# A change to a kernel

A Trainium2 kernel in raw Bass. Each change is traced through the code before it is run; then its result is given, and at the end why.

## The inputs

The reference program's inputs, by name, type and shape:

~~~text
L0_attn_a_x: float32 [16, 512, 128]
L0_attn_a_w_in: float32 [384, 128]
L0_attn_a_b_in: float32 [384]
L0_attn_a_w_out: float32 [128, 128]
L0_attn_a_b_out: float32 [128]
L0_attn_b_Wqkv: float32 [384, 128]
L0_attn_b_Wo: float32 [128, 128]
L0_attn_b_log_xi: float32 [16]
L0_attn_b_pi_gate_logit: float32 [16]
L0_attn_b_e_gate_logit: float32 [16]
L0_ffn_gate_w: float32 [16, 128]
L0_ffn_Wg: float32 [16, 256, 128]
L0_ffn_Wu: float32 [16, 256, 128]
L0_ffn_Wd: float32 [16, 128, 256]
L0_ffn_Ws_g: float32 [256, 128]
L0_ffn_Ws_u: float32 [256, 128]
L0_ffn_Ws_d: float32 [128, 256]
~~~

## The kernel

This version passes the check below. Parts that the changes do not touch are left out, as marked.

~~~python
from contextlib import ExitStack
import math
import numpy as np
import concourse.bass as bass
from concourse import mybir
F32 = mybir.dt.float32
BF16 = mybir.dt.bfloat16
U32 = mybir.dt.uint32
I32 = mybir.dt.int32
ALU = mybir.AluOpType
ACT = mybir.ActivationFunctionType
AX = mybir.AxisListType
P = 128
B, N, D = 16, 512, 128
H, DH = 16, 8
# ... lines 16 to 19 left out
MASKED = -1.0e30
STRIDE_A, SEG_A = 4, 64
SLOT = 64
DECAY_AT, MAX_AT = 6 * DH, 6 * DH + 3
ROWS1, ROWS2 = MAX_AT, MAX_AT + 3
ANGLE_STEPS = (15, 22)
POSITIONS = 1 + DH // 2
POOL_SETUP = {True: 37, False: 35}
SCALE = 1.0 / math.sqrt(DH)
def need(eng, sem, value):
    if isinstance(value, int) and value <= 0:
        return
    eng.wait_ge(sem, value)
def need_apart(eng, sem, value, least):
    if isinstance(value, int):
        return need(eng, sem, value)
    at = eng.to_reg(value)
    eng.wait_ge(sem, least)
    eng.wait_ge(sem, at)
class Count:
    def __init__(self, sem, per_turn):
        self.sem, self.per_turn = sem, per_turn
    def turn(self, i):
        self.base, self.n = self.per_turn * i, 0
# ... lines 44 to 46 left out
    def wait(self, eng):
        eng.wait_ge(self.sem, self.base + self.n)
    def wait_apart(self, eng):
        need_apart(eng, self.sem, self.base + self.n, self.n)
    def end(self, what):
        assert self.n == self.per_turn, (what, self.n, self.per_turn)
def live(m, count):
    return not isinstance(m, int) or 0 <= m < count
def pipeline(eng, body, count, peel, drain):
    for n in range(peel):
        body(n, n % 2, n // 2)
    with eng.Fori(peel // 2, count // 2) as j:
        body(2 * j, 0, j)
        body(2 * j + 1, 1, j)
    for n in range(count, count + drain):
        body(n, n % 2, n // 2)
def moe_block(nc, tag, src, dst, xn_dram, gate_w, w_exp, w_sh, wd_sh):
# ... lines 64 to 68 left out
    HALF = B // 2
    xn_rows = xn_dram.rearrange("b n d -> (b n) d")
    dst_rows = dst.rearrange("b n d -> (b n) d")
    with ExitStack() as ctx:
        def sb(name, shape, dt=F32):
            return ctx.enter_context(nc.sbuf_tensor(f"{tag}_{name}", shape, dt))
        def sem(name):
            return ctx.enter_context(nc.semaphore(f"{tag}_{name}"))
# ... lines 77 to 98 left out
        rows = sb("rows", [P, 2, N])
# ... lines 100 to 154 left out
        def wait_h(eng, n, j):
            if isinstance(n, int) and n < EARLY:
# ... lines 157 to 159 left out
        def wait_y(eng, n):
            if isinstance(n, int) and n < EARLY:
# ... lines 162 to 173 left out
        def _(sp):
            def load_x(b, s):
                sp.dma_start(xr[:, bass.ds(b * T, T), :],
# ... lines 177 to 186 left out
            def norm_step(n, s, half):
                if live(n + 2, B):
                    sp.wait_ge(x_loaded[s], 16 * (half + 1))
# ... lines 190 to 196 left out
            def expert_load(n, s, half):
# ... lines 198 to 206 left out
            def beside_step(n, q, s):
                if not isinstance(n, int) or n + 2 < B:
# ... lines 209 to 211 left out
                if not isinstance(n, int) or n > HALF:
                    store_xn(n - 1, 1 - s)
                if not isinstance(n, int) or q > EARLY:
# ... lines 215 to 235 left out
        def _(pool):
            nc.gpsimd.memset(ident[:], 0.0).then_inc(pool_setup, 1)
            nc.gpsimd.memset(expo[:], -0.5).then_inc(pool_setup, 1)
            nc.gpsimd.iota(roff_i[:], [[0, 1]], base=0, channel_multiplier=1).then_inc(pool_setup, 1)
            pool.wait_ge(pool_setup, 3)
            nc.gpsimd.affine_select(out=ident[:], in_=ident[:], compare_op=ALU.not_equal, fill=1.0, base=0,
                                    pattern=[[-1, P]], channel_multiplier=1).then_inc(pool_setup, 1)
            def rstd_step(n, s, half):
# ... lines 244 to 259 left out
            def indices(e, k):
                return bass.IndirectOffsetOnAxis(ap=tokens[:, e * PAIRS + k:e * PAIRS + k + 1], axis=0)
# ... lines 262 to 298 left out
        def _(act):
            def copy_xnT(n, s, bank):
                act.wait_ge(turned, n + 1)
                need(act, logits_done, n - 1)
                nc.scalar.activation(xnT[:, s, :], ps[:, bank, :], ACT.Copy).then_inc(xnT_ready, 1)
            def copy_logits(m, bank):
                act.wait_ge(logits_done, m + 1)
                nc.scalar.activation(lg[:, bass.ds(m * T, T), :],
                                     ps[:, bank, 0:T * E].rearrange("p (t e) -> p t e", e=E), ACT.Copy)\
                    .then_inc(logits_read, 1)
            def norm_step(n, s, half):
# ... lines 310 to 313 left out
            def exp_half(g):
                act.wait_ge(shifted, g + 1)
                part = lg[:, g * HALF * T:(g + 1) * HALF * T, :]
                nc.scalar.activation(part, part, ACT.Exp).then_inc(exped, 1)
# ... lines 318 to 338 left out
            def beside_step(n, q, s):
                shared_step(q, s, False)
                if not isinstance(n, int) or n > HALF:
                    copy_xnT(n - 1, 1 - s, 1)
                if not isinstance(n, int) or n > HALF + 1:
# ... lines 344 to 364 left out
            def expert_step(n, s, last_expert=False):
                for u in range(UNITS):
                    act.wait_ge(e_gu, UNITS * n + u + 1)
                    if isinstance(n, int) and n == 0 and u < 2:
# ... lines 369 to 383 left out
        def _(pe):
            pe.wait_ge(pool_setup, 4)
            pe.wait_ge(consts_loaded, 48)
            def turn(n, s, bank):
                pe.wait_ge(xn_ready, n + 1)
                for t in range(T):
                    last = nc.tensor.transpose(ps[:, bank, t * P:(t + 1) * P], xn[:, s, t, :], ident[:])
                last.then_inc(turned, 1)
            def logits(m, ms, bank):
                pe.wait_ge(xnT_ready, m + 1)
                for t in range(T):
                    last = nc.tensor.matmul(ps[:, bank, t * E:(t + 1) * E], xnT[:, ms, t * P:(t + 1) * P],
                                            gw[:], start=True, stop=True)
                last.then_inc(logits_done, 1)
            def norm_step(n, s, half):
# ... lines 399 to 448 left out
            def beside_step(n, q, s):
                shared_step(q, s, isinstance(n, int) and n == HALF)
                if not isinstance(n, int) or n > HALF:
                    turn_beside(n - 1, 1 - s)
                if not isinstance(n, int) or n > HALF + 1:
# ... lines 454 to 520 left out
        def _(dve):
            chain = Count(vchain, 2 * T)
            def measure(n, s):
                chain.turn(n)
                dve.wait_ge(x_loaded[s], 8 * (n - s) + 16)
                for t in range(T):
                    chain.add(nc.vector.bn_stats(stats[:, s, t, :], xr[:, bass.ds(n * T + t, 1), :]
# ... lines 528 to 534 left out
            def norm(m, ms):
# ... lines 536 to 538 left out
                for t in range(T):
                    last = nc.vector.tensor_scalar(xn[:, ms, t, :], xr[:, bass.ds(m * T + t, 1), :]
# ... lines 541 to 544 left out
            def norm_step(n, s, half):
# ... lines 546 to 549 left out
            at = [0]
            def link(ins):
                ins.then_inc(router_chain, 1)
                at[0] += 1
                dve.wait_ge(router_chain, at[0])
            def softmax(g):
                part = slice(g * HALF * T, (g + 1) * HALF * T)
                dve.wait_ge(logits_read, (g + 1) * HALF)
                link(nc.vector.tensor_reduce(red[:, part], lg[:, part, :], AX.X, ALU.max))
                nc.vector.tensor_tensor(lg[:, part, :], lg[:, part, :],
                                        red[:, part].unsqueeze(2).to_broadcast([P, HALF * T, E]), ALU.subtract)\
                    .then_inc(shifted, 1)
                dve.wait_ge(exped, g + 1)
                link(nc.vector.tensor_reduce(red[:, part], lg[:, part, :], AX.X, ALU.add))
                link(nc.vector.reciprocal(red[:, part], red[:, part]))
                nc.vector.tensor_tensor(
                    pr[:, g, :, :].rearrange("p t (b e) -> p b t e", e=E),
                    lg[:, part, :].rearrange("p (b t) e -> p b t e", t=T),
                    red[:, part].rearrange("p (b t) -> p b t", t=T).unsqueeze(3).to_broadcast([P, HALF, T, E]),
                    ALU.mult).then_inc(probs_ready, 1)
            def take_rows(g):
                dve.wait_ge(rows_turned, g + 1)
                link(nc.vector.tensor_copy(rows[:, g, :], ps[:, 7, :]))
            def top_round(g, r):
                at8 = slice(8 * r, 8 * r + 8)
                link(nc.vector.max(top[:, g, at8], rows[:, g, :]))
                link(nc.vector.max_index(pos[:, g, at8], top[:, g, at8], rows[:, g, :]))
                if r < ROUNDS - 1:
                    link(nc.vector.match_replace(rows[:, g, :], top[:, g, at8], rows[:, g, :], -1.0))
            def tokens_of(g):
# ... lines 580 to 585 left out
                for a in range(2):
                    rows_a = slice(a * CAP, (a + 1) * CAP)
# ... lines 588 to 593 left out
            def add_x(m, ms):
                dve.wait_ge(down_done, m + 1)
                dve.wait_ge(y_stored[ms], 8 * (m - ms))
                nc.vector.tensor_tensor(y[:, ms, :, :], ps[:, 6, :].rearrange("p (t d) -> p t d", d=D),
                                        xr[:, bass.ds(m * T, T), :], ALU.add).then_inc(y_ready, 1)
            def shared_step(n, s):
                dve.wait_ge(down_done, n - 1)
                for j in range(FJ):
# ... lines 602 to 604 left out
                    if j == 0 and not (isinstance(n, int) and n == EARLY):
# ... lines 606 to 617 left out
            def beside_step(n, q, s):
                measure(n, s)
                if not isinstance(n, int) or n > HALF:
# ... lines 621 to 635 left out
            def weigh(m, ms):
                dve.wait_ge(e_down, m + 1)
                for c in range(2):
                    if not isinstance(m, int) or m >= 2:
                        dve.wait_ge(scattered[c], 16 * PAIRS // 2 * (m - 1))
                    nc.vector.tensor_tensor(
                        eo[:, ms, 4 * c:4 * c + 4, :], ps[:, 6 + c, :].rearrange("p (k d) -> p k d", d=D),
                        weight[:, bass.ds(m, 1), 4 * c:4 * c + 4].rearrange("p a k -> p (a k)")
                        .unsqueeze(2).to_broadcast([P, 4, D]), ALU.mult).then_inc(eo_ready, 1)
            def expert_step(n, s):
                need(dve, e_down, n - 1)
                for u in range(UNITS):
# ... lines 648 to 651 left out
                    if u == 0 and not (isinstance(n, int) and n == 0):
# ... lines 653 to 659 left out
class Step:
    def __init__(self, i, odd, now, before, filled0, read0, first_slot, least=None):
        self.i, self.odd, self.now, self.before = i, odd, now, before
        self.filled0, self.read0, self.first_slot = filled0, read0, first_slot
        self.least = least or self
        self.uses = [u for u in now if u[1]]
        self.uses_before = [u for u in before if u[1]]
        self.at = {label: k for k, (label, _) in enumerate(self.uses)}
    def slot(self, label):
        return (self.first_slot + self.at[label]) % 3
    def filled(self, label):
        return self.filled0 + self.at[label] + 1
    def read(self, label):
        k = self.at[label]
        reader = self.uses[k][1]
        return reader, self.read0[reader] + sum(r == reader for _, r in self.uses[:k + 1])
    def read_before(self, label):
        k = [u[0] for u in self.uses_before].index(label)
        reader = self.uses_before[k][1]
        return reader, self.read0[reader] - sum(r == reader for _, r in self.uses_before[k + 1:])
    def freed(self, label):
        k = self.at[label] - 3
        if k >= 0:
            return self.read(self.uses[k][0])
        if len(self.uses_before) + k >= 0:
            return self.read_before(self.uses_before[k][0])
        return None
def attention_block(nc, tag, src, dst, turns, w_qkv, w_o, causal_tiles, bias=None, gates=None, keep=None):
    whole = causal_tiles
    SETS = H // 4
    WIDE = P // 4
    BANKS = ((0, 1, 2), (3,))
    bank_of = {s: b for b, sets in enumerate(BANKS) for s in sets}
    seen = (lambda t: range(t + 1)) if whole else (lambda t: range(t, t + 1))
    askers = (lambda k: range(k, T)) if whole else (lambda k: range(k, k + 1))
    max_groups = []
    for half in range(2):
        for t in range(T):
# ... lines 698 to 700 left out
            max_groups += [(t, h, heads, n_keys, pitch) for h in range(8 * half, 8 * half + 8, heads)]
    exp_groups = []
    for s in range(SETS):
        heads = range(4 * s, 4 * s + 4)
        if whole:
            exp_groups.append([(h, 2, 512 * (h % 2) + 256 * (h % 4 // 2)) for h in heads])
            for pair in (heads[0:2], heads[2:4]):
                exp_groups.append([(h, 0, 512 * (h % 2)) for h in pair])
                exp_groups.append([(h, k, 512 * (h % 2) + c) for k, c in ((1, 0), (3, 384)) for h in pair])
        else:
            exp_groups += [[(h, k, 512 * (h % 2) + 256 * (k % 2) + P * (h % 4 // 2)) for h in heads
                            for k in (2 * a, 2 * a + 1)] for a in range(2)]
    where = {(h, k): (g, col) for g, parts in enumerate(exp_groups) for h, k, col in parts}
    NG, NM = len(exp_groups), len(max_groups)
    GS = NG // SETS
    RING = 2 * GS
    max_half, exp_half = NM // 2, NG // 2
    split_at, turn_at = (9, 14) if whole else (4, 7)
    LEAD = 3
    def events(i):
        x, m, e, f = (0 <= i + d < turns for d in (2, 1, 0, -1))
# ... lines 722 to 737 left out
        add(f, ("pv33", None))
        for g in range(NG):
            add(e, (f"exp{g}", "act"))
            max_group(g + LEAD)
            add(f and g == 0, ("ot1", None))
            add(m and g == (1 if whole else 0), ("k1", "act"))
            add(m and g == (2 if whole else 0), ("q1", "dve"))
            add(e and g == (4 if whole else 1), ("r1", "act"))
            add(f and g == 1, ("sums", "dve"))
            add(x and g == 1, ("xnT", "dve"))
            add(f and g == 3, ("oT", "act"))
            add(x and g == 2, ("qkv0", "act"))
            add(x and g == 3, ("qkv1", "act"))
            add(f and g == 4, ("proj", "dve"))
            for s in range(SETS - 1):
                for k in range(T):
                    add(e and g == GS * (s + 1) + 1 + (k if whole else 0), (f"pv{s}{k}", None))
            for c in range(4):
                add(x and g == min(split_at + c, NG - 1), (f"split{c}", None))
            add(x and g == min(split_at + 4, NG - 1), ("stack", None))
            add(x and g == turn_at, ("k0", "act"))
# ... lines 759 to 765 stand in the diff
    def step_of(i):
        before = [counts(j) for j in range(-2, i)]
        total = {key: sum(c[key] for c in before) for key in ("filled", "act", "dve")}
        return Step(i, i % 2, events(i), events(i - 1), total["filled"], total, total["filled"] % 3)
    def step_in_loop(n, odd):
        least, full = step_of(2 + odd), counts(2)
        ahead = {key: least.read0[key] + 2 * full[key] * (n - 1) for key in full}
        assert 2 * full["filled"] % 3 == 0
        return Step(2 * n + odd, odd, least.now, least.before, ahead["filled"], ahead, least.first_slot, least)
    def run(eng, work):
        start = turns if loop_pairs == 0 else 1
        for i in range(-2, start + 1):
            work(step_of(i))
        if loop_pairs:
            with eng.Fori(1, 1 + loop_pairs) as n:
                work(step_in_loop(n, 0))
                work(step_in_loop(n, 1))
            for i in range(2 + 2 * loop_pairs, turns + 1):
                work(step_of(i))
    with ExitStack() as ctx:
        def sb(name, shape, dt=F32):
            return ctx.enter_context(nc.sbuf_tensor(f"{tag}_{name}", shape, dt))
        def sem(name):
            return ctx.enter_context(nc.semaphore(f"{tag}_{name}"))
# ... lines 790 to 793 left out
        identh = sb("identh", [P, 2, P], BF16)
        mask_q = sb("mask_q", [P, 2, P], BF16)
        mask_k = sb("mask_k", [P, 2, P], BF16)
        wqkv = sb("wqkv", [P, 3 * D])
        wo = sb("wo", [P, D])
        xr = sb("xr", [P, turns * T, D])
# ... lines 800 to 808 left out
        stk = sb("stk", [P, 2, 2, T * H, SLOT], BF16)
        qT = sb("qT", [P, 2, H // 2, T * P], BF16)
        kT = sb("kT", [P, 2, H // 2, T * P], BF16)
        v1 = sb("v1", [P, T, H, WIDE])
        v1_sets = [(4 * s, (DH + 1) * (s % 3)) for s in range(SETS)]
        mx = sb("mx", [P, T * H])
        mrest = sb("mrest", [P, 2, T * H])
        pT = sb("pT", [P, RING, 1024])
        ot = sb("ot", [P, 2, T * P])
        osum = sb("osum", [P, 2, T * H // 2])
        on = sb("on", [P, T, D])
        oT = sb("oT", [P, T * P])
        y = sb("y", [P, T, D])
        consts_loaded = sem("consts_loaded")
        pool_setup = sem("pool_setup")
        x_loaded = sem("x_loaded")
        vchain = sem("vchain")
        max_chain = sem("max_chain")
        sums_chain = sem("sums_chain")
        var_ready = sem("var_ready")
        rstd_ready = sem("rstd_ready")
        xn_ready = sem("xn_ready")
        psum_filled = sem("psum_filled")
        psum_read = {"act": sem("psum_read_by_scalar"), "dve": sem("psum_read_by_vector")}
        v_copied = sem("v_copied")
        split_done = sem("split_done")
# ... lines 835 to 840 stand in the diff
        y_stored = sem("y_stored")
        setup_chain, setup_act, pool_chain, rotated = (
            sem(name) if whole else None for name in ("setup_chain", "setup_act", "pool_chain", "rotated"))
        if whole:
            lin = sb("lin", [P, 3, H])
            gts = sb("gts", [P, 3, H])
            pos_i = sb("pos_i", [P, T], I32)
            posf = sb("posf", [P, T])
            freq = sb("freq", [P, DH // 2])
            th0 = sb("th0", [P, T, DH // 2])
            th = sb("th", [P, T, H, DH // 2])
            turnsf = sb("turnsf", [P, T * H * DH // 2])
            ang = sb("ang", [P, T * H * DH // 2])
            cs = sb("cs", [P, 2, T, 2, H * DH // 2])
            rot = sb("rot", [P, T, 2 * D])
            tmp = sb("tmp", [P, 4, T, D])
            dec = sb("dec", [P, T * H])
            decr = sb("decr", [P, T * H])
        else:
            brow = sb("brow", [1, 4 * D])
            ones1 = sb("ones1", [1, P])
# ... lines 862 to 867 stand in the diff
        @block.sync
        def _(sp):
            def load(j):
                sp.dma_start(xr[:, bass.ds(j * T, T), :], src(j)).then_inc(x_loaded, 16)
            load(0)
            sp.dma_start(wqkv[:], w_qkv).then_inc(consts_loaded, 16)
            sp.dma_start(wo[:], w_o).then_inc(consts_loaded, 16)
            if whole:
                for c in range(3):
                    sp.dma_start(lin[:, c, :], gates[c].unsqueeze(0).to_broadcast([P, H]))\
                        .then_inc(consts_loaded, 16)
            else:
                sp.dma_start(brow[:], bias).then_inc(consts_loaded, 16)
            if keep:
                sp.dma_start(*keep).then_inc(kept, 16)
            sp.sem_inc(y_free, 1)
            def work(step):
                i = step.i
                for label, _ in step.now:
                    if label == "stats":
                        if not isinstance(i, int) or i > -2:
# ... lines 889 to 899 left out
        def _(pool):
            if whole:
                nc.gpsimd.iota(pos_i[:], [[P, T]], base=0, channel_multiplier=1).then_inc(pool_setup, 1)
# ... lines 903 to 905 left out
            first = POSITIONS if whole else 0
# ... lines 907 to 909 left out
            nc.gpsimd.memset(mask_k[:], 0.0).then_inc(pool_setup, 1)
            nc.gpsimd.memset(identh[:], 0.0).then_inc(pool_setup, 1)
            nc.gpsimd.memset(stk[:, :, :, :, DECAY_AT:SLOT].rearrange("p a b n s -> p (a b n) s"), 0.0)\
                .then_inc(pool_setup, 1)
            nc.gpsimd.memset(v1[:], 0.0).then_inc(pool_setup, 1)
            pool.wait_ge(pool_setup, first + 7)
            nc.gpsimd.affine_select(out=ident[:], in_=ident[:], compare_op=ALU.not_equal, fill=1.0, base=0,
                                    pattern=[[-1, P]], channel_multiplier=1).then_inc(pool_setup, 1)
            for rows in range(2):
                pool.wait_ge(pool_setup, first + 8 + 6 * rows)
                for half in range(2):
                    here = slice(SLOT * rows, SLOT * rows + SLOT)
                    nc.gpsimd.affine_select(out=identh[here, half, :], in_=identh[here, half, :],
                                            compare_op=ALU.not_equal, fill=1.0, base=SLOT * half,
                                            pattern=[[-1, P]], channel_multiplier=1).then_inc(pool_setup, 1)
                    nc.gpsimd.affine_select(out=mask_q[here, half, :], in_=mask_q[here, half, :],
                                            compare_op=ALU.is_ge, fill=MASKED, base=SLOT * half,
                                            pattern=[[-1, P]], channel_multiplier=1).then_inc(pool_setup, 1)
                    nc.gpsimd.affine_select(out=mask_k[here, half, :], in_=mask_k[here, half, :],
                                            compare_op=ALU.is_ge, fill=MASKED, base=-SLOT * half,
                                            pattern=[[1, P]], channel_multiplier=-1).then_inc(pool_setup, 1)
            pool.wait_ge(pool_setup, first + 20)
            for h, c in v1_sets:
                nc.gpsimd.memset(v1[:, :, h:h + 4, c + DH:c + DH + 1], 1.0).then_inc(pool_setup, 1)
            for turn in range(2):
                nc.gpsimd.memset(stk[:, turn, 0, :, DECAY_AT:DECAY_AT + 3], 1.0).then_inc(pool_setup, 1)
                nc.gpsimd.memset(stk[:, turn, 1, :, MAX_AT:MAX_AT + 3], 1.0).then_inc(pool_setup, 1)
            pool.wait_ge(pool_setup, first + 28)
            nc.gpsimd.tensor_copy(identb[:], ident[:]).then_inc(pool_setup, 1)
            for n in range(3):
                c = (DH + 1) * n
                nc.gpsimd.tensor_copy(select[:, n, :, :],
                                      ident[:].rearrange("p (j c) -> p j c", c=WIDE)[:, :, c:c + DH + 1])\
                    .then_inc(pool_setup, 1)
            if not whole:
                nc.gpsimd.memset(ones1[:], 1.0).then_inc(pool_setup, 1)
                pool.wait_ge(pool_setup, 33)
                nc.gpsimd.memset(mask_q[:, 1, 0:SEG_A], MASKED).then_inc(pool_setup, 1)
# ... lines 948 to 953 stand in the diff
                if "aggregate" in labels:
                    pool.wait_ge(var_ready, j + 1)
                    nc.gpsimd.tensor_tensor(rstd[:], ve[:], expo[:], ALU.pow).then_inc(rstd_ready, 1)
                if "exp0" in labels:
                    if "pv33" in labels:
                        need_apart(pool, pv_done, SETS * i, SETS * step.least.i)
                    for h, c in v1_sets:
                        last = nc.gpsimd.tensor_copy(v1[:, :, h:h + 4, c:c + DH],
# ... lines 962 to 967 stand in the diff
                    chain.turn(j)
                    wait_read(pool, step, "qkv1")
                    even, one = (qkv[:, odd, :, bass.ds(o, D, step=2)] for o in range(2))
                    cos, sin = (cs[:, c, :, :, :].rearrange("p t a x -> p t (a x)") for c in range(2))
                    for c, (a, b) in enumerate(((even, cos), (one, sin), (even, sin), (one, cos))):
                        chain.add(nc.gpsimd.tensor_tensor(tmp[:, c, :, :], a, b, ALU.mult))
                    chain.wait(pool)
                    need(pool, split_done, j)
                    nc.gpsimd.tensor_tensor(rot[:, :, bass.ds(0, D, step=2)], tmp[:, 0, :, :], tmp[:, 1, :, :],
                                            ALU.subtract)
# ... lines 978 to 983 stand in the diff
            if whole:
                act.wait_ge(consts_loaded, 80)
                nc.scalar.activation(gts[:, :, :], lin[:, :, :], ACT.Exp, scale=-1.0).then_inc(setup_act, 1)
                for c in range(2):
                    act.wait_ge(setup_chain, ANGLE_STEPS[c])
                    nc.scalar.activation(cs[:, c, :, 0, :], ang[:].rearrange("p (t x) -> p t x", t=T), ACT.Sin)
                    nc.scalar.activation(cs[:, c, :, 1, :], ang[:].rearrange("p (t x) -> p t x", t=T), ACT.Sin)\
                        .then_inc(setup_act, 1)
            def work(step):
                i, odd = step.i, step.odd
                for label, reader in step.now:
                    if label == "stack":
                        act.wait_ge(split_done, i + 3)
                        for a, b in ((0, 1), (0, 2), (4, 3)):
                            last = nc.scalar.activation(stk[:, odd, 0, :, b * DH:(b + 1) * DH],
                                                        stk[:, odd, 0, :, a * DH:(a + 1) * DH], ACT.Copy)
                        last.then_inc(stack_ready["act"], 1)
                    if label[:2] == "ot":
                        b = int(label[2:])
                        act.wait_ge(pv_done, SETS * (i - 1) + BANKS[b][-1] + 1)
                        nc.scalar.activation(ot[:, b, :], ps[:, 6 + b, :], ACT.Copy).then_inc(ot_copied, 1)
                    if reader != "act":
# ... lines 1006 to 1008 left out
                    if label[:3] == "exp":
                        g = int(label[3:])
                        if g % GS == 0:
                            need(act, pv_done, SETS * i + g // GS - 1)
                        nc.scalar.activation(pT[:, g % RING, :], here, ACT.Exp, scale=SCALE)\
                            .then_inc(psum_read["act"], 1)
                    elif label[:3] == "qkv":
                        c = int(label[3:])
                        if c == 0:
                            need(act, v_copied, i + 1)
                            need(act, split_done, i + 1)
                        nc.scalar.activation(qkv[:, odd, 2 * c:2 * c + 2, :],
                                             here.rearrange("p (a x) -> p a x", a=2)[:, :, 0:3 * D],
                                             ACT.Copy).then_inc(psum_read["act"], 1)
                    elif label == "oT":
                        nc.scalar.activation(oT[:], here[:, 0:T * P], ACT.Copy).then_inc(psum_read["act"], 1)
                    else:
                        out, turn = {"k0": (kT, odd), "k1": (kT, 1 - odd), "r0": (qT, odd), "r1": (qT, odd)}[label]
                        c = int(label[1])
                        nc.scalar.activation(out[:, turn, 4 * c:4 * c + 4, :],
                                             here.bitcast(BF16).rearrange("p (a x) -> p a x", a=4),
                                             ACT.Copy).then_inc(psum_read["act"], 1)
            run(act, work)
        @block.tensor
        def _(pe):
            pe.wait_ge(pool_setup, POOL_SETUP[whole])
            pe.wait_ge(consts_loaded, 80 if whole else 48)
# ... lines 1036 to 1050 stand in the diff
                             if use(step.least) is not None and use(step.least)[0] == reader]
                    if found:
                        count, use = max(found, key=lambda x: x[0])
                        need_apart(pe, psum_read[reader], use(step)[1], count)
            def work(step):
                i, odd, least = step.i, step.odd, step.least.i
                for label, reader in step.now:
# ... lines 1058 to 1066 stand in the diff
                        b = bank_of[s]
                        for h in range(4 * s, 4 * s + 4):
                            g, col = where[h, k]
                            n_q, row = len(askers(k)) * P, WIDE * (h % 4)
                            last = nc.tensor.matmul(ps[row:row + WIDE, 6 + b, k * P:k * P + n_q],
                                                    v1[:, k, h, :], pT[:, g % RING, col:col + n_q],
                                                    start=(s == BANKS[b][0] and k == 0),
                                                    stop=(s == BANKS[b][-1] and k == T - 1),
                                                    tile_position=(0, row))
                        if k == T - 1:
                            last.then_inc(pv_done, 1)
                    if not reader:
                        continue
                    out = slot(step.slot(label))
                    needed = {"max0": [lambda x: x.read_before("k0"), lambda x: x.read_before("q0")],
                              f"max{max_half}": [lambda x: x.read("k1"), lambda x: x.read("q1")],
                              "exp0": [lambda x: x.read("r0")], f"exp{exp_half}": [lambda x: x.read("r1")],
                              "qkv0": [lambda x: x.read("xnT")], "oT": [lambda x: x.read("sums")],
                              "proj": [lambda x: x.read("oT")]}.get(label, [])
                    wait_reads(step, lambda x: x.freed(label), *needed)
                    kind, number = label.rstrip("0123456789"), int("0" + label.lstrip("abcdefghijklmnopqrstuvwxyzTN"))
                    if kind in ("k", "q", "r"):
                        turn = 1 - odd if label in ("k1", "q1") else odd
                        if label == "k0":
                            need_apart(pe, stack_ready["dve"], i + 3, least + 3)
                        if label == "q0":
                            need_apart(pe, stack_ready["act"], i + 3, least + 3)
                        if label == "r0":
                            need_apart(pe, neg_max_ready, i + 1, least + 1)
                        for pair in range(4 * number, 4 * number + 4):
                            for t in range(T):
                                at = ((pair % 4) * T + t) * P
                                last = nc.tensor.transpose(
                                    out.bitcast(BF16)[:, at:at + P],
                                    stk[:, turn, int(kind == "k"), t * H + 2 * pair:t * H + 2 * pair + 2, :]
                                    .rearrange("p a s -> p (a s)"), identb[:])
                    elif kind == "max":
                        t, h0, heads, n_keys, pitch = max_groups[number]
                        for h in range(h0, h0 + heads):
                            col = 512 * (h % 2) + pitch * ((h - h0) // 2)
                            nc.tensor.matmul(out[:, col:col + n_keys], side(qT, 1 - odd, h, ROWS1, t * P, P),
                                             side(kT, 1 - odd, h, ROWS1, seen(t)[0] * P, n_keys),
                                             start=h < h0 + 2, stop=False, skip_group_check=True)
                        each = heads // 2
                        for half, bank in ((0, 0), (0, 1), (1, 0), (1, 1)):
                            rows = slice(SLOT * bank, SLOT * bank + SLOT)
                            diag = out[:, 512 * bank:512 * bank + each * pitch].rearrange("p (x k) -> p x k", k=pitch)
                            last = nc.tensor.matmul(diag[:, :, n_keys - P:n_keys], identh[rows, half, :],
                                                    mask_q[rows, half, :].unsqueeze(1).to_broadcast([SLOT, each, P]),
                                                    start=False, stop=True, skip_group_check=True)
                    elif kind == "exp":
# ... lines 1118 to 1135 stand in the diff
                            last = nc.tensor.transpose(out[:, t * P:(t + 1) * P], xn[:, t, :], ident[:])
                    elif kind == "qkv":
                        for a in range(2):
                            t = 2 * number + a
                            part = out[:, 512 * a:512 * a + 3 * D]
                            last = nc.tensor.matmul(part, xnT[:, t * P:(t + 1) * P], wqkv[:], start=True, stop=whole)
                            if not whole:
                                last = nc.tensor.matmul(part, ones1[:], brow[0:1, 0:3 * D], start=False, stop=True)
                    elif kind == "sums":
                        need_apart(pe, ot_copied, 2 * i, 2 * least)
                        for b, sets in enumerate(BANKS):
                            for t in range(T):
                                at = 512 * (t // 2) + ((t % 2) * H + 4 * sets[0]) * (DH + 1)
                                last = nc.tensor.matmul(out[:, at:at + 4 * len(sets) * (DH + 1)],
                                                        ot[:, b, t * P:(t + 1) * P],
                                                        select[:, 0:len(sets), :, :]
                                                        .rearrange("p s j e -> p (s j e)"), start=True, stop=True)
                    elif kind == "oT":
                        for t in range(T):
                            last = nc.tensor.transpose(out[:, t * P:(t + 1) * P], on[:, t, :], ident[:])
                    elif kind == "proj":
                        for t in range(T):
                            part = out[:, t * D:(t + 1) * D]
                            last = nc.tensor.matmul(part, oT[:, t * P:(t + 1) * P], wo[:], start=True, stop=whole)
                            if not whole:
                                last = nc.tensor.matmul(part, ones1[:], brow[0:1, 3 * D:4 * D],
# ... lines 1162 to 1165 left out
        def _(dve):
            if not whole:
                dve.wait_ge(pool_setup, POOL_SETUP[whole])
            at = [0]
            def link(ins):
                ins.then_inc(setup_chain, 1)
                at[0] += 1
                dve.wait_ge(setup_chain, at[0])
            def angles(c):
# ... lines 1175 to 1187 left out
                assert at[0] == ANGLE_STEPS[c], at
            def setup_gates():
# ... lines 1190 to 1194 left out
                link(nc.vector.tensor_tensor(th0[:, :, :], posf[:].unsqueeze(2).to_broadcast([P, T, DH // 2]),
                                             freq[:].unsqueeze(1).to_broadcast([P, T, DH // 2]), ALU.mult))
                for t in range(T):
                    link(nc.vector.tensor_tensor(th[:, t, :, :], th0[:, t:t + 1, :].to_broadcast([P, H, DH // 2]),
                                                 gts[:, 1, :].unsqueeze(2).to_broadcast([P, H, DH // 2]), ALU.mult))
                angles(0)
            def setup_decay():
                link(nc.vector.tensor_tensor(gts[:, 0, :], gts[:, 0, :], gts[:, 2, :], ALU.mult))
                dec_v = dec[:].rearrange("p (t h) -> p t h", h=H)
                link(nc.vector.tensor_tensor(dec_v, posf[:].unsqueeze(2).to_broadcast([P, T, H]),
                                             gts[:, 0:1, :].to_broadcast([P, T, H]), ALU.mult))
                link(nc.vector.tensor_scalar(dec[:], dec[:], 1.0 / SCALE, None, ALU.mult))
                dve.wait_ge(pool_setup, POOL_SETUP[whole])
# ... lines 1208 to 1218 left out
            def parts_step(step, c_step):
                source = rot if whole else qkv[:, step.odd, :, :]
                def part(c, n):
                    return stk[:, step.odd, c, :, n * DH:(n + 1) * DH].rearrange("p (t h) e -> p t h e", h=H)
# ... lines 1223 to 1226 left out
                if c_step == 0:
                    if whole:
# ... lines 1229 to 1231 left out
                    if "r1" in step.at:
                        dve.wait_ge(psum_filled, step.filled("r1"))
                    for c in range(2):
                        chain.add(nc.vector.tensor_copy(part(c, 0), whole_value(c)))
                elif c_step == 1:
                    chain.wait(dve)
                    for c in range(2):
                        chain.add(nc.vector.tensor_tensor(left(c), whole_value(c), part(c, 0), ALU.subtract))
                elif c_step == 2:
                    chain.wait(dve)
                    for c in range(2):
                        chain.add(nc.vector.tensor_copy(part(c, 4), left(c)))
                else:
                    chain.wait(dve)
                    for c, n in ((0, 5), (1, 2)):
                        last = nc.vector.tensor_tensor(part(c, n), left(c), part(c, 4), ALU.subtract)
                    last.then_inc(split_done, 1)
            def work(step):
                i, j, odd = step.i, step.i + 2, step.odd
                setup_now = whole and isinstance(i, int) and i == -2
                def tile(t):
                    return xr[:, bass.ds(j * T + t, 1), :].rearrange("p a d -> p (a d)")
                for label, reader in step.now:
# ... lines 1255 to 1259 left out
                    elif label == "aggregate":
                        need_apart(dve, vchain, chain.base + chain.n, PARTS_CHAIN * (step.least.i + 2) + chain.n)
# ... lines 1262 to 1275 left out
                    elif label == "stack":
                        dve.wait_ge(split_done, j + 1)
                        for a, b in ((0, 3), (0, 5), (4, 1)):
                            last = nc.vector.tensor_copy(stk[:, odd, 1, :, b * DH:(b + 1) * DH],
                                                         stk[:, odd, 1, :, a * DH:(a + 1) * DH])
                        last.then_inc(stack_ready["dve"], 1)
                        chain.end("norm and parts")
                    elif label == "negative_max":
                        q_max = [stk[:, 1 - odd, 0, :, MAX_AT + c] for c in range(3)]
# ... lines 1285 to 1297 left out
                    if reader != "dve":
# ... lines 1299 to 1301 left out
                    if label[:3] == "max":
                        t, h0, heads, n_keys, pitch = max_groups[int(label[3:])]
                        nc.vector.tensor_reduce(
                            mx[:, t * H + h0:t * H + h0 + heads].rearrange("p (x a) -> p a x", a=2),
                            here.rearrange("p (a x k) -> p a x k", a=2, k=pitch)[:, :, :, 0:n_keys],
                            AX.X, ALU.max).then_inc(psum_read["dve"], 1)
                    elif label == "xnT":
                        nc.vector.tensor_copy(xnT[:], here[:, 0:T * P]).then_inc(psum_read["dve"], 1)
# ... lines 1310 to 1312 left out
                    elif label in ("q0", "q1"):
                        c, turn = (0, odd) if label == "q0" else (1, 1 - odd)
                        nc.vector.tensor_copy(qT[:, turn, 4 * c:4 * c + 4, :],
                                              here.bitcast(BF16).rearrange("p (a x) -> p a x", a=4))\
                            .then_inc(psum_read["dve"], 1)
                    elif label == "sums":
# ... lines 1319 to 1323 left out
                        nc.vector.tensor_tensor(on[:, :, :].rearrange("p (a t) (h e) -> p a (t h) e", a=2, e=DH),
                                                sums[:, :, :, 0:DH],
                                                osum[:, :, :].unsqueeze(3).to_broadcast([P, 2, T // 2 * H, DH]),
                                                ALU.mult).then_inc(psum_read["dve"], 1)
                    elif label == "proj":
                        dve.wait_ge(y_free, i)
                        nc.vector.tensor_tensor(y[:, :, :], here[:, 0:T * D].rearrange("p (t d) -> p t d", d=D),
                                                xr[:, bass.ds((i - 1) * T, T), :], ALU.add)\
                            .then_inc(psum_read["dve"], 1)
            run(dve, work)
def kernel(**inputs):
# ... lines 1335 to 1338 left out
    def put(name, a):
        a = np.ascontiguousarray(a)
        arrays[name] = a
        return nc.dram_tensor(name, a.shape, mybir.dt.from_np(a.dtype), kind="ExternalInput").ap()
# ... lines 1343 to 1363 left out
    attention_block(nc, "a", lambda i: every4[:, bass.ds(i * T, T), 0, :],
                    lambda i: every4_out[:, bass.ds(i * T, T), 0, :], B // T, wa, oa, False, bias=bias,
# ... lines 1366 to 1372 left out
~~~

## The check

Each version is built for the chip and then run in the instruction-level simulator with its race detector on. The run must end, and the outputs must be finite and agree with the reference within bounds. A version can fail by a data race, a semaphore race, a deadlock, NaN or inf, wrong values, a read of memory that it has not written, or a refusal by the build. The simulator fills memory that was never written with NaN and refuses most reads of bytes that still belong to an earlier tile.

## Change 1, to the kernel above

~~~diff
--- before.py
+++ after.py
@@ -759,7 +759,7 @@
             add(x and g == min(turn_at + 1, NG - 1), ("q0", "dve"))
         add(m, ("negative_max", None))
         return out
-    loop_pairs = max(0, (turns - 4) // 2)
+    loop_pairs = 0
     def counts(i):
         uses = [r for _, r in events(i) if r]
         return {"filled": len(uses), **{r: uses.count(r) for r in ("act", "dve")}}
@@ -835,6 +835,7 @@
         stack_ready = {"act": sem("q_stack_ready"), "dve": sem("k_stack_ready")}
         neg_max_ready = sem("neg_max_ready")
         pv_done = sem("pv_done")
+        masked = sem("masked")
         ot_copied = sem("ot_copied")
         y_free = sem("y_free")
         kept = sem("kept") if keep else None
@@ -862,6 +863,16 @@
         block = ctx.enter_context(nc.Block())
         def slot(k):
             return ps[:, 2 * k:2 * k + 2, :].rearrange("p a c -> p (a c)")
+        def diagonals(tile, g):
+            parts = sorted(col for _, _, col in exp_groups[g])
+            gap = parts[1] - parts[0]
+            assert parts == [parts[0] + gap * x for x in range(len(parts))] or len(parts) == 4, parts
+            if gap == P:
+                return [tile[:, parts[0]:parts[0] + len(parts) * P].rearrange("p (x k) -> p x k", k=P)]
+            if gap == 384:
+                banks = tile.rearrange("p (a x k) -> p a x k", a=2, k=P)
+                return [banks[:, a, bass.ds(0, 2, step=3), :] for a in range(2)]
+            return [tile.rearrange("p (x k) -> p x k", k=gap)[:, :, 0:P]]
         def wait_read(eng, step, label):
             reader, count = step.read(label)
             eng.wait_ge(psum_read[reader], count)
@@ -948,6 +959,21 @@
                 pool.wait_ge(pool_setup, 34)
                 nc.gpsimd.memset(mask_k[:, 0, SEG_A:P], MASKED).then_inc(pool_setup, 1)
             chain = Count(pool_chain, 4)
+            def mask_group(step, g):
+                reader, count = step.read(f"exp{g}")
+                if not isinstance(count, int):
+                    pool.wait_ge(psum_read[reader], pool.to_reg(count))
+                pool.wait_ge(psum_read[reader], step.least.read(f"exp{g}")[1])
+                for part in diagonals(pT[:, g % RING, :], g):
+                    n = part.shape[1]
+                    last = nc.gpsimd.affine_select(out=part, in_=part, compare_op=ALU.is_ge, fill=0.0, base=0,
+                                                   pattern=[[0, n], [1, P]], channel_multiplier=-1)
+                    if not whole:
+                        later = part[:, :, SEG_A:P]
+                        last = nc.gpsimd.affine_select(out=later, in_=later, compare_op=ALU.is_ge, fill=0.0,
+                                                       base=-SEG_A, pattern=[[0, n], [0, P - SEG_A]],
+                                                       channel_multiplier=1)
+                last.then_inc(masked, 1)
             def work(step):
                 i, j, odd = step.i, step.i + 2, step.odd
                 labels = [label for label, _ in step.now]
@@ -962,6 +988,8 @@
                                                      qkv[:, odd, :, 2 * D + h * DH:2 * D + (h + 4) * DH]
                                                      .rearrange("p t (h e) -> p t h e", e=DH))
                     last.then_inc(v_copied, 1)
+                for g in range(NG // 2 if "exp0" in labels else 0):
+                    mask_group(step, g)
                 if "qkv1" in labels and whole:
                     if isinstance(i, int) and i == -2:
                         pool.wait_ge(setup_act, 3)
@@ -978,6 +1006,8 @@
                     nc.gpsimd.tensor_tensor(rot[:, :, bass.ds(1, D, step=2)], tmp[:, 2, :, :], tmp[:, 3, :, :],
                                             ALU.add).then_inc(rotated, 1)
                     chain.end("rotation")
+                for g in range(NG // 2 if "exp0" in labels else NG, NG):
+                    mask_group(step, g)
             run(pool, work)
         @block.scalar
         def _(act):
@@ -1036,15 +1066,6 @@
             def side(x, turn, h, rows, c0, n):
                 r0 = SLOT * (h % 2)
                 return x[r0:r0 + rows, turn, h // 2, c0:c0 + n]
-            def ps_strided(out, first, count, gap):
-                if gap == P:
-                    return out[:, first:first + count * P].rearrange("p (x k) -> p x k", k=P)
-                whole_bank = out[:, first // 512 * 512:first // 512 * 512 + 512]
-                at = first % 512
-                if 512 % gap == 0:
-                    return whole_bank.rearrange("p (x k) -> p x k", k=gap)[:, at // gap:at // gap + count, at % gap:at % gap + P]
-                assert at == 0 and gap == 384 and count == 2
-                return whole_bank.rearrange("p (x k) -> p x k", k=P)[:, bass.ds(0, 2, step=3), :]
             def wait_reads(step, *uses):
                 for reader in psum_read:
                     found = [(use(step.least)[1], use) for use in uses
@@ -1058,9 +1079,9 @@
                     if label[:2] == "pv":
                         s, k = int(label[2]), int(label[3])
                         if k == 0 and s < SETS - 1:
-                            wait_reads(step, lambda x: x.read(f"exp{GS * (s + 1) - 1}"))
+                            need_apart(pe, masked, NG * i + GS * (s + 1), NG * least + GS * (s + 1))
                         elif k == 0:
-                            wait_reads(step, lambda x: x.read_before(f"exp{NG - 1}"))
+                            need_apart(pe, masked, NG * i, NG * least)
                         if s == 0 and k == 0:
                             need_apart(pe, v_copied, i + 1, least + 1)
                             need_apart(pe, ot_copied, 2 * i, 2 * least)
@@ -1118,18 +1139,10 @@
                         begun = set()
                         for h, k, col in exp_groups[number]:
                             n_q = len(askers(k)) * P
-                            nc.tensor.matmul(out[:, col:col + n_q], side(kT, odd, h, ROWS2, k * P, P),
+                            last = nc.tensor.matmul(out[:, col:col + n_q], side(kT, odd, h, ROWS2, k * P, P),
                                              side(qT, odd, h, ROWS2, k * P, n_q),
-                                             start=h % 2 not in begun, stop=False, skip_group_check=True)
+                                             start=h % 2 not in begun, stop=True, skip_group_check=True)
                             begun.add(h % 2)
-                        for half, bank in ((0, 0), (0, 1), (1, 0), (1, 1)):
-                            rows = slice(SLOT * bank, SLOT * bank + SLOT)
-                            at = sorted(col - 512 * bank for h, _, col in exp_groups[number] if h % 2 == bank)
-                            gap = at[1] - at[0] if len(at) > 1 else P
-                            assert at == [at[0] + gap * x for x in range(len(at))], at
-                            last = nc.tensor.matmul(ps_strided(out, 512 * bank + at[0], len(at), gap), identh[rows, half, :],
-                                                    mask_k[rows, half, :].unsqueeze(1).to_broadcast([SLOT, len(at), P]),
-                                                    start=False, stop=True, skip_group_check=True)
                     elif kind == "xnT":
                         need_apart(pe, xn_ready, i + 3, least + 3)
                         for t in range(T):
~~~

### Trace

1. The diff, hunk by hunk.
   - `loop_pairs = 0`: every turn is unrolled.
   - New semaphore `masked`.
   - New helper `diagonals`, giving views of a `pT` ring slot.
   - New Pool function `mask_group`: waits on `psum_read`, runs `affine_select` in place on `pT`, increments `masked`.
   - Pool calls it for groups 0..NG/2-1 before the rotation and for the rest after it.
   - `ps_strided` is removed.
   - The PE `pv` waits move from `psum_read` to `masked`.
   - The PE `exp` groups lose their four `identh`/`mask_k` matmuls, and `last` becomes the final score matmul.

2. Unrolling. With `loop_pairs` 0, `start = turns` and `range(-2, start + 1)` gives i = -2..turns. That covers the tail step `turns`, which has only `f` events. For block "a", turns is B // T = 4 (T = N/P = 4), so the old value was already max(0, 0) = 0. Every count is then an int, so `need_apart` becomes `need`, and in `mask_group` the `to_reg` branch is skipped. `step.least` is the step itself. Nothing changes in meaning here.

3. Shapes of `diagonals`, whole case. GS = 5, NG = 20, RING = 10.
   - The k = 2 group has columns 0, 256, 512, 768. Gap 256 gives [P, 4, 128], the first 128 of each 256-column block, which is the diagonal tile.
   - The k = 0 group has 0, 512. Gap 512 gives [P, 2, 128].
   - The (1, 3) group has 0, 384, 512, 896. The assertion passes on `len(parts) == 4`. Each bank gives blocks 0 and 3, hence columns 0, 384 and 512, 896.
   - Local case: 8 parts at 0..896, gap 128, one view [P, 8, 128]; GS = 2, NG = 8, RING = 4.
   All views stay inside 1024 columns, and `pT` is fp32 SBUF, so Pool may touch it.

4. Mask sense. The score matmul has `kT` as stationary, so keys lie on partitions and queries on columns. The value is query minus partition, kept where >= 0: causal. For the local block the second select covers queries 64..127 and keeps partition - 64 >= 0. That matches the old `mask_k[:, 0, SEG_A:P] = MASKED`, which struck keys 0..63. The values agree.

5. Does exponentiating before the mask overflow? Row maxima still come from the `mask_q` groups, so a future key can exceed the maximum. In the whole block the decay row adds a position-dependent term up to 127 positions ahead. Its size depends on gate lines left out. `affine_select` selects rather than multiplies, so a large value becomes 0.0. This stays possible but not shown.

6. Does PSUM accumulation survive without the mask matmuls? `start=h % 2 not in begun` still clears each of the two banks once per group. Later matmuls write other columns, whose bits are clear, and overwrite. Even heads use rows 0..63 and bank 0 of the slot, odd heads rows 64..127 and bank 1, so row tiles do not share a bank. `last` is the last issued matmul; the Trainium skill's TensorE page says matmuls complete in program order, so `psum_filled` is sound provided the unseen increment still attaches to `last`.

7. Order across engines on `pT`. ACT writes exp g and increments `psum_read["act"]`; Pool waits for `read(f"exp{g}")`; PE waits for `masked`. At i = 0, whole, pv00 waits 5, pv10 waits 10, pv20 waits 15. pv30 sits in step 1 and waits NG * 1 = 20. Local: 2, 4, 6, then 8. Each group increments once, on its last select. Off-diagonal columns, which Pool does not write, are ordered through Pool's wait on ACT.
   Reuse: ACT at exp10 waits `pv_done` >= 4i + 1, meaning PE consumed slots 0..4, which PE did after Pool masked them. The write after Pool's write is thus ordered.

8. Can Pool's fixed order close a cycle? At step i Pool copies `v1` before its masks, waiting `pv_done` >= 4i. That needs the previous turn's 20 masks, issued by the end of the previous Pool step. Masks 0..9 need exp0..exp9, whose ACT writes need at most `pv_done` >= 4i + 0 at g = 5. The rotation needs qkv1, listed at g = 3. DVE's split0 comes after exp9 in the list, and the PSUM uses that exp9 waits for are listed before it, so Pool can reach the rotation. Masks 10..14 follow; pv20 sits at g = 16 and needs 15. exp15 needs `pv_done` 4i + 2, which needs `masked` 10. No cycle appears. In steps without `exp0` the second range is `range(NG, NG)`, empty.

9. Neighbours on the Pool queue itself. In the local block:
   `last = nc.gpsimd.affine_select(out=part, in_=part, ...)` writes [128, 8, 128] of the slot. Next comes `last = nc.gpsimd.affine_select(out=later, in_=later, ...)` with `later = part[:, :, SEG_A:P]`. The second reads and rewrites 8 × 64 columns that the first has just written. Is there a wait or increment between them? The first carries no `then_inc`, `last` is overwritten, and only the second increments `masked`. There is no `pool.wait_ge` between them either.

10. Is queue order enough? The Trainium skill's GPSIMD page says consecutive Pool instructions are not a barrier between Q7 cores; core k serves its own 16 partitions and starts the next instruction when its share is done. A same-partition pair therefore stays on one core, and the stale-read case named there involves another core's partitions. On silicon the bytes are plausibly right. A race detector that asks for a semaphore edge is a different test. The surrounding code pays for such an edge at comparable places: `pool.wait_ge(pool_setup, 3)` between the memset and the in-place select of `ident`, `chain.wait(pool)` between `tmp` and `rot`, which are elementwise on the same partitions, and `pool.wait_ge(pool_setup, 33)` before `mask_q` is overwritten. The new pair alone has a direct read-after-write with none.

11. The whole block has no such pair: its (1, 3) group issues two selects on disjoint columns, and Pool's next access to that slot comes a ring later through PE and ACT. The fault is confined to block "a", and recurs on all 8 groups of every turn.

12. Weighing. Values, counts, ring reuse and progress close. Overflow from the decay is possible but unshown. The unordered pair of selects on `pT` in the local block is present on every schedule, from its first mask group. The forecast is a data race reported there; the main doubt is whether same-core Pool order is accepted as ordering.

Verdict before the run: it fails with a data race (chance of passing: 27 in 100).

### Result

The version failed with a data race.

~~~text
RaceCondition: Single-core race (core 0)
READ(a_pT) without proper synchronization with prior op WRITE(a_pT) which is Pool instruction #48, but this READ is only synchronized with Pool instructions through #42.
Prior Instruction I-162 :  PL TensorScalarAffineSelect wait:S[a_psum_read_by_scalar]>=9 out=[dt.float32@a_pT_set:[[4096, 128], [1, 1024]]] in=[R[Pool_zero], dt.float32@a_pT_set:[[4096, 128], [1, 1024]]] base=0 pattern=[[0, 8], [1, 128]] channel_multiplier=-1 compare_op=AluOpType.is_ge fill_value=nan 
Current Instruction I-163 :  PL TensorScalarAffineSelect out=[dt.float32@a_pT_set+64:[[4096, 128], [128, 8], [1, 64]]] in=[R[Pool_zero], dt.float32@a_pT_set+64:[[4096, 128], [128, 8], [1, 64]]] base=-64 pattern=[[0, 8], [0, 64]] channel_multiplier=1 compare_op=AluOpType.is_ge fill_value=nan  update:S[a_masked]++1
~~~

## Trying a fix

Steps 9 and 10 found this: current I-163 reads `a_pT_set+64` while synchronized only through Pool #42, and prior I-162, Pool #48, wrote those bytes. Completion of the first select must be counted and awaited before the second; the whole block has only disjoint selects and needs none.

~~~diff
--- before.py
+++ after.py
@@ -837,4 +837,5 @@
         pv_done = sem("pv_done")
         masked = sem("masked")
+        mask_chain = None if whole else sem("mask_chain")
         ot_copied = sem("ot_copied")
         y_free = sem("y_free")
@@ -970,4 +971,6 @@
                                                    pattern=[[0, n], [1, P]], channel_multiplier=-1)
                     if not whole:
+                        last.then_inc(mask_chain, 1)
+                        need_apart(pool, mask_chain, NG * step.i + g + 1, NG * step.least.i + g + 1)
                         later = part[:, :, SEG_A:P]
                         last = nc.gpsimd.affine_select(out=later, in_=later, compare_op=ALU.is_ge, fill=0.0,
~~~

Each local group has one view, so its first select raises `mask_chain` to exactly `NG * i + g + 1`, and Pool waits for that before I-163's successor reads. The next increment follows that wait, and `masked` keeps its counts. Remaining risks are one more semaphore in the local block and a hidden fault in the whole block, chiefly large exponentials before masking. The traced order elsewhere closes, so a pass is more likely than not. Chance of passing: 80 in 100.

The patched version passed the check.

The run confirms that waiting on `mask_chain` between the overlapping selects cures the fault under this check; the patched version was not run on a chip. It gives up only overlap between the two local selects. The forecast's "before I-163's successor reads" is false: the wait stands before the second select, I-163 itself. With `loop_pairs = 0` only the integer path of `need_apart` was tested in the attention blocks. No other printed pair needs this wait.

## Why change 1 failed

The deciding rule comes from the race message: a read needs a synchronized edge to the earlier write, and program order on one Pool queue is not one. Before the change Pool did not touch `pT`; the `mask_k` matmuls masked the scores in PSUM.

On a chip (not run), both operands start at partition 0 and span 128 partitions, so each Q7 core rereads only its own partitions. The stale read that the GPSIMD page names involves partitions a different core wrote, so likely only the checker objects.

The trace in hindsight. Step 9 decided it, with the missing `then_inc` and the missing wait. Step 10 weighed same-core order correctly, and the result settles its doubt: the detector does not accept that order.

One side detail is loose. Step 6 says "Even heads use rows 0..63 and bank 0 of the slot, odd heads rows 64..127". `ROWS2` is 6 * 8 + 3 + 3 = 54, so the operands cover rows 0..53 and 64..117. The separation it argued still holds.

Step 2 took T = 4 from N/P, since its definition is left out. Step 5's overflow doubt rested on left-out gate lines. The patched version has the same exponent-then-mask order and met the bounds on the test inputs, with nothing shown for a chip.

To carry over. When a Pool instruction reads SBUF bytes that an earlier Pool instruction wrote, check that a semaphore increment covering the completion of the earlier one is waited on, or that an explicit drain stands, before the later one. This checker demands such a wait or an explicit drain even where both instructions start at the same partition.
